# A change to a kernel

A Trainium2 kernel in raw Bass. Each change is traced through the code before it is run; then its result is given, and at the end why.

## The inputs

From the reference program:

~~~python
kernel_name = 'mk_conv_preact_d2_conv_nchw64_r2_238195'
~~~

The reference program's inputs, by name, type and shape:

~~~text
x: float32 [4, 32, 128, 128]
L0_conv_W_in: float32 [255, 32]
L0_conv_W_dw: float32 [85, 1, 3, 3]
L0_conv_fft_weight: float32 [85, 1, 1, 8, 5]
L0_conv_W_out: float32 [32, 85]
L1_conv_W_in: float32 [255, 32]
L1_conv_W_dw: float32 [85, 1, 3, 3]
L1_conv_fft_weight: float32 [85, 1, 1, 8, 5]
L1_conv_W_out: float32 [32, 85]
~~~

## The kernel

This version passes the check below.

~~~python
from contextlib import ExitStack
import numpy as np
import concourse.bass as bass
import concourse.mybir as mybir
F32 = mybir.dt.float32
F16 = mybir.dt.float16
I32 = mybir.dt.int32
ALU = mybir.AluOpType
ACT = mybir.ActivationFunctionType
AX = mybir.AxisListType
RMAX = bass.bass_isa.ReduceOp.max
LAYERS = 2
B, C, H, W = 4, 32, 128, 128
HID = 85
P = 8
TH, TW = 8, 16
PIX = TH * TW
STRIPS = H // TH
TPS = W // TW
POS = STRIPS * TPS
SC = TH * (W + 2)
SW = TH * W
GC = B * HID
XS = 16.0
WS = 32.0
BS = 256.0
SS = XS * WS
UNROLL = 2 * TPS
EPS = 1e-5
MAIN, REST = 0, 1
PASSES = [(MAIN, -1), (MAIN, 0), (MAIN, 1), (MAIN, -1), (MAIN, 0), (MAIN, 1), (REST, -1), (REST, 1)]
NPASS = len(PASSES)
TAPS = 14
GROUPS = [[(0, -1, 0), (0, 0, 0), (0, 1, 0), (1, 0, 0)], [(1, -1, 0), (1, 1, 0), (1, -1, 1), (1, 1, 1)]]
def build(nc, x_in, w_in, w_dw, w_fft, w_out, basis, eye16, eye32, fold, y_out):
    ctx = ExitStack()
    with ctx:
        def sb(name, shape, dt=F32):
            return ctx.enter_context(nc.sbuf_tensor(name, shape, dt))
        def sem(name):
            return ctx.enter_context(nc.semaphore(name))
        x = sb("x", [128, H + 2, W])
        xn = sb("xn", [128, 2, TH + 2, W])
        parts = [sb(f"parts{i}", [128, 2, 3, SC], F16) for i in range(2)]
        stack = [sb(f"stack{i}", [128, 2, B, SC], F16) for i in range(2)]
        bas = sb("bas", [128, 4, 128], F16)
        id16 = sb("id16", [128, 128], F16)
        id32 = sb("id32", [128, 128])
        fold_sb = sb("fold_sb", [P * (P // 2 + 1), 128])
        win = sb("win", [128, 3 * HID])
        wdw = sb("wdw", [128, 9 * HID])
        fft = sb("fft", [P * (P // 2 + 1), HID])
        v32 = sb("v32", [128, 9, HID])
        vh = sb("vh", [128, 9, HID], F16)
        vl = sb("vl", [128, 9, HID], F16)
        wh = sb("wh", [128, 3 * HID], F16)
        wl = sb("wl", [128, 3 * HID], F16)
        amax = sb("amax", [128, 3])
        amaxr = sb("amaxr", [128, 3])
        m2 = sb("m2", [128, 2])
        p2 = sb("p2", [128, 2])
        ip2 = sb("ip2", [128, 2])
        cw = [sb(f"cw{i}", [128, NPASS, HID], F16) for i in range(LAYERS)]
        gw = [sb(f"gw{i}", [128, 2, HID], F16) for i in range(LAYERS)]
        fw = [sb(f"fw{i}", [128, 2, GC], F16) for i in range(LAYERS)]
        weff = [sb(f"weff{i}", [128, HID]) for i in range(LAYERS)]
        wo = [sb(f"wo{i}", [HID, C]) for i in range(LAYERS)]
        gsc = [sb(f"gsc{i}", [128, 1]) for i in range(LAYERS)]
        osc = [sb(f"osc{i}", [128, 1]) for i in range(LAYERS)]
        st = sb("st", [128, 2 * STRIPS, 6])
        mv = sb("mv", [128, 2])
        ve = sb("ve", [128, 1])
        sd = sb("sd", [128, 1])
        nr = sb("nr", [128, 4])
        rstd = sb("rstd", [128, 1])
        xt = sb("xt", [128, 2, 256], F16)
        fh = sb("fh", [128, 2, 128], F16)
        fl = sb("fl", [128, 2, 128], F16)
        g = sb("g", [128, 2, GC])
        y32 = sb("y32", [128, 2, GC])
        yh = sb("yh", [128, 2, GC], F16)
        yl = sb("yl", [128, 2, GC], F16)
        f = sb("f", [128, 2, GC])
        ft = sb("ft", [HID, 2, B * 128])
        def bank(name):
            return ctx.enter_context(nc.psum_tensor(name, [128, 512], F32))
        ps_s = [bank("ps_s0"), bank("ps_s1")]
        ps_g, ps_xt, ps_x, ps_z, ps_ft, ps_o = (bank(n) for n in ("ps_g", "ps_xt", "ps_x", "ps_z", "ps_ft", "ps_o"))
        s_const = sem("s_const")
        s_w = [sem(f"s_w{i}") for i in range(LAYERS)]
        s_wo = sem("s_wo")
        s_x = [sem(f"s_x{i}") for i in range(STRIPS)]
        s_zero = sem("s_zero")
        s_amax = sem("s_amax")
        s_all = sem("s_all")
        s_fold = sem("s_fold")
        s_chain = sem("s_chain")
        s_v = sem("s_v")
        s_tap = sem("s_tap")
        s_cw = sem("s_cw")
        s_var = sem("s_var")
        s_sd = sem("s_sd")
        s_xn = sem("s_xn")
        s_xh = sem("s_xh")
        s_xl = sem("s_xl")
        s_stk = [sem("s_stk0"), sem("s_stk1")]
        s_xtp = sem("s_xtp")
        s_xt = sem("s_xt")
        s_fp = sem("s_fp")
        s_fh = sem("s_fh")
        s_fl = sem("s_fl")
        s_z = sem("s_z")
        s_y = sem("s_y")
        s_yh = sem("s_yh")
        s_yl = sem("s_yl")
        s_gate = sem("s_gate")
        s_gelu = sem("s_gelu")
        s_s = sem("s_s")
        s_f = sem("s_f")
        s_ftp = sem("s_ftp")
        s_ft = sem("s_ft")
        s_o = sem("s_o")
        s_res = sem("s_res")
        s_out = sem("s_out")
        block = ctx.enter_context(nc.Block())
        def need(eng, semaphore, value):
            if not isinstance(value, int) or value > 0:
                eng.wait_ge(semaphore, value)
        LEAD = 4
        FIRST = 4
        ITERS = (POS - LEAD - FIRST) // UNROLL
        TAIL = FIRST + ITERS * UNROLL
        def schedule(eng, step):
            for i in range(-LEAD, FIRST):
                step(i, 0, True)
            with eng.Fori(0, ITERS) as it:
                for i in range(FIRST, FIRST + UNROLL):
                    step(i, it, False)
            for i in range(TAIL, POS + 2):
                step(i, 0, True)
        def live(i, offset, edge):
            return not edge or 0 <= i + offset < POS
        def staged(i):
            return i // TPS + 2, i % TPS - 4
        def store(sp, s):
            sp.wait_ge(s_res, (LAYERS - 1) * POS + (s + 1) * TPS)
            sp.dma_start(y_out[:, s * SW:(s + 1) * SW], x[:, 1 + TH * s:1 + TH * s + TH, :].rearrange("p r w -> p (r w)")).then_inc(s_out, 16)
        @block.sync
        def _(sp):
            def load_weights(l):
                if l:
                    sp.wait_ge(s_cw, l)
                for b in range(B):
                    sp.dma_start(win[C * b:C * b + C, :], w_in[l]).then_inc(s_w[l], 16)
                sp.dma_start(wdw[:, :], w_dw[l].partition_broadcast(128)).then_inc(s_w[l], 16)
                sp.dma_start(fft[:, :], w_fft[l]).then_inc(s_w[l], 16)
            load_weights(0)
            sp.dma_start(fold_sb[:, :], fold).then_inc(s_const, 16)
            sp.dma_start(bas[:, :, :], basis).then_inc(s_const, 16)
            sp.dma_start(id16[:, :], eye16).then_inc(s_const, 16)
            sp.dma_start(id32[:, :], eye32).then_inc(s_const, 16)
            for s in range(STRIPS):
                sp.dma_start(x[:, 1 + TH * s:1 + TH * s + TH, :].rearrange("p r w -> p (r w)"), x_in[:, s * SW:(s + 1) * SW]).then_inc(s_x[s], 16)
            for l in range(LAYERS):
                sp.dma_start(wo[l][:, :], w_out[l]).then_inc(s_wo, 16)
            load_weights(1)
            for l in range(LAYERS):
                for s in range(STRIPS):
                    need(sp, s_s, l * POS + (s - 1) * TPS)
                    sp.wait_ge(s_xh, 3 * (l * STRIPS + s + 1))
                    sp.wait_ge(s_xl, 3 * (l * STRIPS + s + 1))
                    for kind in (MAIN, REST):
                        for k, (part, dy, dx) in enumerate(GROUPS[kind]):
                            for b in range(B):
                                sp.dma_start(stack[s % 2][C * k:C * k + C, kind, b, 0:SC - TH * dx],
                                             parts[s % 2][C * b:C * b + C, part, 1 + dy, TH * dx:SC])\
                                    .then_inc(s_stk[s % 2], 16)
                    if l == LAYERS - 1 and s >= 2:
                        store(sp, s - 2)
            for s in (STRIPS - 2, STRIPS - 1):
                store(sp, s)
            sp.wait_ge(s_out, 16 * STRIPS)
        @block.tensor
        def _(pe):
            mm = nc.tensor.matmul
            pe.wait_ge(s_const, 64)
            for l in range(LAYERS):
                pe.wait_ge(s_w[l], 16 * (B + 2))
                need(pe, s_cw, l)
                mm(ps_z[:, 0:HID], fold_sb[:, :], fft[:, :], start=True, stop=True).then_inc(s_fold, 1)
            for l in range(LAYERS):
                pe.wait_ge(s_cw, l + 1)
                pe.wait_ge(s_tap, TAPS * (l + 1))
                pe.wait_ge(s_wo, 16 * LAYERS)
                base = l * POS
                def step(i, it, edge, l=l, base=base):
                    n = base + i + UNROLL * it
                    sk = stack[(i // TPS) % 2]
                    s = ps_s[i % 2]
                    def conv(b):
                        for m, (kind, dx) in enumerate(PASSES):
                            col = TH * (1 + TW * (i % TPS) + dx)
                            pix = sk[:, kind, b, col:col + PIX]
                            mm(s[:, HID * b:HID * (b + 1)], pix, cw[l][:, m, :],
                               start=(b == 0 and m == 0), stop=False)
                            if m == 1:
                                for part in range(2):
                                    gate = mm(ps_g[:, HID * b:HID * (b + 1)], pix, gw[l][:, part, :],
                                              start=(b == 0 and part == 0), stop=(b == B - 1 and part == 1))
                        if b == B - 1:
                            gate.then_inc(s_gate, 1)
                    if live(i, 0, edge):
                        if i % TPS == 0:
                            strips = l * (STRIPS // 2) + i // UNROLL + 1 + it
                            pe.wait_ge(s_stk[(i // TPS) % 2], strips * 16 * 8 * B)
                        need(pe, s_f, n - 1)
                        need(pe, s_gelu, n)
                        conv(0)
                    if live(i, 4, edge):
                        if (i + 4) % TPS == 0:
                            strips = l * STRIPS + (i + 4) // TPS + 1 + 2 * it
                            pe.wait_ge(s_xh, 3 * strips)
                            pe.wait_ge(s_xl, 3 * strips)
                        need(pe, s_xt, n + 4)
                        col = TH * (1 + TW * ((i + 4) % TPS))
                        for part in range(2):
                            t = mm(ps_xt[:, 128 * part:128 * part + 128],
                                   parts[((i + 4) // TPS) % 2][:, part, 1, col:col + PIX], id16[:, :],
                                   start=(part == 0), stop=(part == 1))
                        t.then_inc(s_xtp, 1)
                    if live(i, 0, edge):
                        conv(1)
                    if live(i, 3, edge):
                        k = (i + 3) % 2
                        need(pe, s_xt, n + 4)
                        need(pe, s_fh, n + 3)
                        need(pe, s_fl, n + 3)
                        mm(ps_x[:, 0:128], xt[:, k, 0:128], bas[:, 0, :], start=True, stop=False)
                        mm(ps_x[:, 0:128], xt[:, k, 0:128], bas[:, 1, :], start=False, stop=False)
                        mm(ps_x[:, 0:128], xt[:, k, 128:256], bas[:, 0, :], start=False, stop=True).then_inc(s_fp, 1)
                    if live(i, 0, edge):
                        conv(2)
                    if live(i, 2, edge):
                        k = i % 2
                        need(pe, s_fh, n + 3)
                        need(pe, s_fl, n + 3)
                        need(pe, s_y, n + 2)
                        mm(ps_z[:, 0:GC], fh[:, k, :], fw[l][:, 0, :], start=True, stop=False)
                        mm(ps_z[:, 0:GC], fh[:, k, :], fw[l][:, 1, :], start=False, stop=False)
                        mm(ps_z[:, 0:GC], fl[:, k, :], fw[l][:, 0, :], start=False, stop=True).then_inc(s_z, 1)
                    if live(i, 0, edge):
                        conv(3)
                        k = i % 2
                        need(pe, s_yh, n + 1)
                        mm(s[:, 0:GC], bas[:, 2, :], yh[:, k, :], start=False, stop=False)
                        mm(s[:, 0:GC], bas[:, 3, :], yh[:, k, :], start=False, stop=False)
                        need(pe, s_yl, n + 1)
                        mm(s[:, 0:GC], bas[:, 2, :], yl[:, k, :], start=False, stop=True).then_inc(s_s, 1)
                    if live(i, -1, edge):
                        k = (i - 1) % 2
                        need(pe, s_f, n)
                        need(pe, s_ft, n - 1)
                        for b in range(B):
                            t = nc.tensor.transpose(ps_ft[0:HID, b * 128:(b + 1) * 128],
                                                    f[:, k, HID * b:HID * (b + 1)], id32[:, :])
                        t.then_inc(s_ftp, 1)
                    if live(i, -2, edge):
                        k = i % 2
                        need(pe, s_ft, n - 1)
                        need(pe, s_res, n - 2)
                        for b in range(B):
                            o = mm(ps_o[C * b:C * b + C, 0:128], wo[l][:, :], ft[:, k, b * 128:(b + 1) * 128],
                                   start=True, stop=True)
                        o.then_inc(s_o, 1)
                schedule(pe, step)
        @block.scalar
        def _(act):
            for l in range(LAYERS):
                base = l * POS
                act.wait_ge(s_var, l + 1)
                nc.scalar.activation(sd[:, :], ve[:, :], ACT.Sqrt).then_inc(s_sd, 1)
                if l == 0:
                    act.wait_ge(s_zero, 6)
                def hi_part(s, it, dy, l=l):
                    act.wait_ge(s_xn, l * STRIPS + s + 2 * it + 1)
                    if dy == -1:
                        need(act, s_stk[s % 2], (l * (STRIPS // 2) + s // 2 + it) * 16 * 8 * B)
                        need(act, s_xtp, l * POS + (s - 1 + 2 * it) * TPS)
                    nc.scalar.activation(
                        parts[s % 2][:, 0, 1 + dy, TH:TH + SW].rearrange("p (w r) -> p w r", r=TH),
                        xn[:, s % 2, 1 + dy:1 + dy + TH, :].rearrange("p r w -> p w r"),
                        ACT.Copy).then_inc(s_xh, 1)
                for dy in (-1, 0, 1):
                    hi_part(0, 0, dy)
                def step(i, it, edge, l=l, base=base):
                    n = base + i + UNROLL * it
                    if live(i, 4, edge):
                        need(act, s_xtp, n + 5)
                        need(act, s_fp, n + 3)
                        nc.scalar.activation(xt[:, i % 2, :], ps_xt[:, 0:256], ACT.Copy).then_inc(s_xt, 1)
                    if live(i, 3, edge):
                        need(act, s_fp, n + 4)
                        need(act, s_z, n + 2)
                        nc.scalar.activation(fh[:, (i + 3) % 2, :], ps_x[:, 0:128], ACT.Copy,
                                             scale=1.0 / BS).then_inc(s_fh, 1)
                    if live(i, 0, edge):
                        need(act, s_gate, n + 1)
                        need(act, s_f, n - 1)
                        nc.scalar.activation(g[:, i % 2, :], ps_g[:, 0:GC], ACT.Gelu,
                                             scale=gsc[l][:, 0:1]).then_inc(s_gelu, 1)
                    if live(i, 2, edge):
                        need(act, s_y, n + 3)
                        need(act, s_s, n + 1)
                        nc.scalar.activation(yh[:, i % 2, :], y32[:, i % 2, :], ACT.Copy).then_inc(s_yh, 1)
                    if live(i, -1, edge):
                        need(act, s_ftp, n)
                        need(act, s_o, n - 2)
                        nc.scalar.activation(ft[:, (i - 1) % 2, :], ps_ft[0:HID, 0:B * 128],
                                             ACT.Copy).then_inc(s_ft, 1)
                    s, k = staged(i)
                    if 0 <= k < 3 and (not edge or s < STRIPS):
                        hi_part(s, it, k - 1)
                act.wait_ge(s_cw, l + 1)
                schedule(act, step)
        @block.gpsimd
        def _(pool):
            for l in range(LAYERS):
                pool.wait_ge(s_amax, l + 1)
                nc.gpsimd.partition_all_reduce(amaxr[:, :], amax[:, :], 128, RMAX).then_inc(s_all, 1)
                pool.wait_ge(s_v, l + 1)
                for m0, part in ((0, vh), (3, vl)):
                    for k, (_, dy, _) in enumerate(GROUPS[MAIN]):
                        rows = slice(C * k, C * k + C)
                        nc.gpsimd.tensor_copy(cw[l][rows, m0:m0 + 3, :],
                                              part[rows, 3 * dy + 3:3 * dy + 6, :]).then_inc(s_tap, 1)
                for m in (6, 7):
                    for k, (_, dy, gx) in enumerate(GROUPS[REST]):
                        tap = PASSES[m][1] + gx
                        if abs(tap) > 1:
                            continue
                        rows = slice(C * k, C * k + C)
                        nc.gpsimd.tensor_copy(cw[l][rows, m, :], vh[rows, 3 * dy + 3 + tap + 1, :]).then_inc(s_tap, 1)
                pool.wait_ge(s_tap, TAPS * (l + 1))
            for l in range(LAYERS):
                base = l * POS
                def step(i, it, edge, base=base):
                    n = base + i + UNROLL * it
                    if live(i, 2, edge):
                        k = i % 2
                        need(pool, s_yh, n + 3)
                        need(pool, s_s, n + 1)
                        nc.gpsimd.tensor_tensor(yl[:, k, :], y32[:, k, :], yh[:, k, :],
                                                ALU.subtract).then_inc(s_yl, 1)
                schedule(pool, step)
        @block.vector
        def _(dve):
            links = [0]
            v = nc.vector
            def link(ins):
                links[0] += 1
                ins.then_inc(s_chain, 1)
                dve.wait_ge(s_chain, links[0])
            for i in range(2):
                v.memset(parts[i][:, :, :, 0:TH], 0.0).then_inc(s_zero, 1)
                v.memset(parts[i][:, :, :, SC - TH:SC], 0.0).then_inc(s_zero, 1)
                v.memset(stack[i][:, REST, :, SC - TH:SC], 0.0).then_inc(s_zero, 1)
            v.memset(x[:, 0, :], 0.0)
            v.memset(x[:, H + 1, :], 0.0)
            def prepare(l):
                v.memset(cw[l][:, :, :], 0.0)
                v.memset(gw[l][:, :, :], 0.0)
                v.memset(fw[l][:, :, :], 0.0)
                link(v.memset(amax[:, :], 0.0))
                dve.wait_ge(s_w[l], 16 * (B + 2))
                v.tensor_reduce(amax[:, 0:1], win[:, :], AX.X, ALU.max, apply_absolute_value=True)
                v.tensor_reduce(amax[:, 1:2], wdw[:, :], AX.X, ALU.max, apply_absolute_value=True)
                v.tensor_reduce(amax[0:40, 2:3], fft[:, :], AX.X, ALU.max,
                                apply_absolute_value=True).then_inc(s_amax, 1)
                dve.wait_ge(s_all, l + 1)
                v.tensor_scalar(m2[:, 0:1], amaxr[:, 0:1], 1e-30, None, ALU.max)
                link(v.scalar_tensor_tensor(m2[:, 1:2], amaxr[:, 1:2], 1e-30, amaxr[:, 2:3], ALU.max, ALU.max))
                link(v.tensor_scalar(p2[:, :].bitcast(I32), m2[:, :].bitcast(I32), 0x7F800000, None,
                                     ALU.bitwise_and))
                link(v.reciprocal(ip2[:, :], p2[:, :]))
                v.tensor_scalar(gsc[l][:, :], p2[:, 0:1], 1.0 / SS, None, ALU.mult)
                v.tensor_scalar(osc[l][:, :], p2[:, 0:1], p2[:, 1:2], 1.0 / SS, ALU.mult, ALU.mult)
                v.tensor_scalar(win[:, :], win[:, :], ip2[:, 0:1], WS, ALU.mult, ALU.mult)
                link(v.tensor_scalar(wdw[:, :], wdw[:, :], ip2[:, 1:2], None, ALU.mult))
                dve.wait_ge(s_fold, l + 1)
                v.tensor_scalar(weff[l][:, :], ps_z[:, 0:HID], ip2[:, 1:2], 1.0 / BS, ALU.mult, ALU.mult)
                v.tensor_copy(wh[:, :], win[:, :])
                link(v.tensor_tensor(v32[:, :, :], wdw[:, :].rearrange("p (t o) -> p t o", t=9),
                                     win[:, None, 0:HID].broadcast_to([128, 9, HID]), ALU.mult))
                v.tensor_tensor(wl[:, :], win[:, :], wh[:, :], ALU.subtract)
                link(v.tensor_copy(vh[:, :, :], v32[:, :, :]))
                v.tensor_tensor(vl[:, :, :], v32[:, :, :], vh[:, :, :], ALU.subtract).then_inc(s_v, 1)
                for part, src in enumerate((wh, wl)):
                    for group in (1, 3):
                        rows = slice(C * group, C * group + C)
                        v.tensor_copy(gw[l][rows, part, :], src[rows, 2 * HID:3 * HID])
                    for b in range(B):
                        rows = slice(C * b, C * b + C)
                        last = v.tensor_copy(fw[l][rows, part, HID * b:HID * b + HID], src[rows, HID:2 * HID])
                last.then_inc(s_cw, 1)
            def strip_stats(s, it=0):
                for h in range(2):
                    row = 1 + TH * s + TH // 2 * h + 2 * TH * it
                    last = v.bn_stats(st[:, bass.ds(2 * s + h + 4 * it, 1), :].rearrange("p a b -> p (a b)"),
                                      x[:, bass.ds(row, TH // 2), :].rearrange("p r w -> p (r w)"))
                return last
            prepare(0)
            for s in range(STRIPS):
                dve.wait_ge(s_x[s], 16)
                last = strip_stats(s)
            link(last)
            for l in range(LAYERS):
                base = l * POS
                link(v.bn_aggr(mv[:, :], st[:, :, :].rearrange("p a b -> p (a b)")))
                link(v.tensor_scalar(ve[:, :], mv[:, 1:2], EPS, None, ALU.add))
                v.memset(nr[:, 3:4], 0.0).then_inc(s_var, 1)
                dve.wait_ge(s_sd, l + 1)
                link(v.reciprocal(nr[:, 0:1], sd[:, :]))
                link(v.tensor_scalar(nr[:, 1:2], nr[:, 0:1], nr[:, 0:1], ve[:, 0:1], ALU.mult, ALU.mult))
                link(v.tensor_scalar(nr[:, 2:3], nr[:, 1:2], -0.5, 1.5, ALU.mult, ALU.add))
                link(v.tensor_scalar(rstd[:, :], nr[:, 2:3], nr[:, 0:1], XS, ALU.mult, ALU.mult))
                for row in (0, H + 1):
                    last = v.tensor_scalar(x[:, row, :], x[:, row, :], 0.0, mv[:, 0:1], ALU.mult, ALU.add)
                link(last)
                def norm(s, it, l=l):
                    need(dve, s_xl, 3 * (l * STRIPS + s - 1 + 2 * it))
                    v.tensor_scalar(xn[:, s % 2, :, :], x[:, bass.ds(TH * s + 2 * TH * it, TH + 2), :], mv[:, 0:1],
                                    rstd[:, 0:1], ALU.subtract, ALU.mult).then_inc(s_xn, 1)
                def lo_part(s, it, dy, l=l):
                    dve.wait_ge(s_xh, 3 * (l * STRIPS + s + 2 * it) + dy + 2)
                    part = parts[s % 2][:, :, 1 + dy, TH:TH + SW].rearrange("p a (w r) -> p a w r", r=TH)
                    v.tensor_tensor(part[:, 1], xn[:, s % 2, 1 + dy:1 + dy + TH, :].rearrange("p r w -> p w r"),
                                    part[:, 0], ALU.subtract).then_inc(s_xl, 1)
                norm(0, 0)
                for dy in (-1, 0, 1):
                    lo_part(0, 0, dy)
                if l == 0:
                    prepare(1)
                def step(i, it, edge, l=l, base=base):
                    n = base + i + UNROLL * it
                    if live(i, -1, edge):
                        k = (i - 1) % 2
                        need(dve, s_s, n)
                        need(dve, s_gelu, n)
                        if l + 1 < LAYERS and i % TPS == 2:
                            need(dve, s_res, n - 2)
                        need(dve, s_ftp, n - 2)
                        v.tensor_tensor(f[:, k, :], ps_s[k][:, 0:GC], g[:, k, :], ALU.mult).then_inc(s_f, 1)
                        if l + 1 < LAYERS and i % TPS == 2 and i > TPS:
                            strip_stats(i // TPS - 1, it)
                    if live(i, 3, edge):
                        k = (i + 3) % 2
                        need(dve, s_fh, n + 4)
                        need(dve, s_z, n + 2)
                        v.scalar_tensor_tensor(fl[:, k, :], ps_x[:, 0:128], 1.0 / BS, fh[:, k, :],
                                               ALU.mult, ALU.subtract).then_inc(s_fl, 1)
                    if live(i, 2, edge):
                        k = i % 2
                        need(dve, s_z, n + 3)
                        need(dve, s_yl, n + 1)
                        v.tensor_tensor(y32[:, k, :].rearrange("p (b o) -> p b o", b=B),
                                        ps_z[:, 0:GC].rearrange("p (b o) -> p b o", b=B),
                                        weff[l][:, None, :].broadcast_to([128, B, HID]),
                                        ALU.mult).then_inc(s_y, 1)
                    if live(i, -2, edge):
                        q = i - 2
                        need(dve, s_o, n - 1)
                        xv = x[:, bass.ds(1 + TH * (q // TPS) + 2 * TH * it, TH),
                               TW * (q % TPS):TW * (q % TPS) + TW].rearrange("p r w -> p w r")
                        v.scalar_tensor_tensor(xv, ps_o[:, 0:128].rearrange("p (w r) -> p w r", r=TH),
                                               osc[l][:, 0:1], xv, ALU.mult, ALU.add).then_inc(s_res, 1)
                    s, k = staged(i)
                    if k >= 0 and (not edge or s < STRIPS):
                        if k == 0:
                            norm(s, it)
                        else:
                            lo_part(s, it, k - 2)
                schedule(dve, step)
                if l + 1 < LAYERS:
                    dve.wait_ge(s_res, base + POS)
                    link(strip_stats(STRIPS - 1))
def fourier():
    yy, xx = np.meshgrid(np.arange(P), np.arange(P), indexing="ij")
    comps, sources, seen = [], [], set()
    for kh in range(P):
        for kw in range(P // 2 + 1):
            if (kh, kw) in seen:
                continue
            mirror = ((-kh) % P, (-kw) % P)
            seen |= {(kh, kw), mirror}
            theta = 2 * np.pi * (kh * yy + kw * xx) / P
            src = [(kh, kw), mirror] if kw in (0, P // 2) else [(kh, kw)]
            if mirror == (kh, kw):
                comps.append(np.cos(theta) / P)
                sources.append(src[:1])
            else:
                for wave in (np.cos(theta), np.sin(theta)):
                    comps.append(wave * np.sqrt(2) / P)
                    sources.append(src)
    assert len(comps) == P * P
    return np.stack([c.reshape(-1) for c in comps], 1), sources
def constants():
    basis, sources = fourier()
    full = np.zeros((PIX, PIX))
    for pix in range(PIX):
        c, r = divmod(pix, TH)
        full[pix, (c // P) * P * P:(c // P + 1) * P * P] = basis[r * P + c % P]
    full *= BS
    packed = np.zeros((128, 4, 128), np.float16)
    for k, m in enumerate((full, full.T)):
        packed[:, 2 * k] = m.astype(np.float16)
        packed[:, 2 * k + 1] = (m - packed[:, 2 * k].astype(np.float64)).astype(np.float16)
    fold = np.zeros((P * (P // 2 + 1), 128), np.float32)
    for k, src in enumerate(sources):
        for kh, kw in src:
            fold[kh * (P // 2 + 1) + kw, [k, P * P + k]] += 1.0 / len(src)
    return {"basis": packed, "eye16": np.eye(128, dtype=np.float16), "eye32": np.eye(128, dtype=np.float32),
            "fold": fold}
def kernel(**inputs):
    import concourse.bacc as bacc
    from concourse.bass_utils import run_bass_kernel_spmd
    arrays = {"x": np.ascontiguousarray(np.asarray(inputs["x"]).reshape(B * C, H * W))}
    for l in range(LAYERS):
        raw = {k: np.asarray(inputs[f"L{l}_conv_{k}"]) for k in ("W_in", "W_dw", "fft_weight", "W_out")}
        arrays[f"w_in{l}"] = np.ascontiguousarray(raw["W_in"].T)
        arrays[f"w_dw{l}"] = np.ascontiguousarray(raw["W_dw"].reshape(HID, 9).T.reshape(9 * HID))
        arrays[f"w_fft{l}"] = np.ascontiguousarray(raw["fft_weight"].reshape(HID, -1).T)
        arrays[f"w_out{l}"] = np.ascontiguousarray(raw["W_out"].T)
    arrays.update(constants())
    nc = bacc.Bacc("TRN2", target_bir_lowering=False, num_devices=1)
    ap = {k: nc.dram_tensor("in_" + k, a.shape, mybir.dt.from_np(a.dtype), kind="ExternalInput").ap()
          for k, a in arrays.items()}
    y = nc.dram_tensor("out_y", (B * C, H * W), F32, kind="ExternalOutput").ap()
    per_layer = [[ap[f"{k}{l}"] for l in range(LAYERS)] for k in ("w_in", "w_dw", "w_fft", "w_out")]
    build(nc, ap["x"], *per_layer, ap["basis"], ap["eye16"], ap["eye32"], ap["fold"], y)
    got = run_bass_kernel_spmd(nc, [{"in_" + k: a for k, a in arrays.items()}], core_ids=[0])
    return got.results[0]["out_y"].reshape(B, C, H, W)
~~~

## The check

Each version is built for the chip and then run in the instruction-level simulator with its race detector on. The run must end, and the outputs must be finite and agree with the reference within bounds. A version can fail by a data race, a semaphore race, a deadlock, NaN or inf, wrong values, a read of memory that it has not written, or a refusal by the build. The simulator fills memory that was never written with NaN and refuses most reads of bytes that still belong to an earlier tile.

## Change 1, to the kernel above

~~~diff
--- before.py
+++ after.py
@@ -21,6 +21,7 @@
 SC = TH * (W + 2)
 SW = TH * W
 GC = B * HID
+HC = GC // 2
 XS = 16.0
 WS = 32.0
 BS = 256.0
@@ -30,6 +31,7 @@
 MAIN, REST = 0, 1
 PASSES = [(MAIN, -1), (MAIN, 0), (MAIN, 1), (MAIN, -1), (MAIN, 0), (MAIN, 1), (REST, -1), (REST, 1)]
 NPASS = len(PASSES)
+COPIES = 12
 TAPS = 14
 GROUPS = [[(0, -1, 0), (0, 0, 0), (0, 1, 0), (1, 0, 0)], [(1, -1, 0), (1, 1, 0), (1, -1, 1), (1, 1, 1)]]
 def build(nc, x_in, w_in, w_dw, w_fft, w_out, basis, eye16, eye32, fold, y_out):
@@ -62,15 +64,15 @@
         ip2 = sb("ip2", [128, 2])
         cw = [sb(f"cw{i}", [128, NPASS, HID], F16) for i in range(LAYERS)]
         gw = [sb(f"gw{i}", [128, 2, HID], F16) for i in range(LAYERS)]
-        fw = [sb(f"fw{i}", [128, 2, GC], F16) for i in range(LAYERS)]
-        weff = [sb(f"weff{i}", [128, HID]) for i in range(LAYERS)]
+        fw = [sb(f"fw{i}", [128, 2, HC], F16) for i in range(LAYERS)]
+        weff = [sb(f"weff{i}", [128, HC]) for i in range(LAYERS)]
         wo = [sb(f"wo{i}", [HID, C]) for i in range(LAYERS)]
         gsc = [sb(f"gsc{i}", [128, 1]) for i in range(LAYERS)]
         osc = [sb(f"osc{i}", [128, 1]) for i in range(LAYERS)]
         st = sb("st", [128, 2 * STRIPS, 6])
         mv = sb("mv", [128, 2])
         ve = sb("ve", [128, 1])
-        sd = sb("sd", [128, 1])
+        power = sb("power", [128, 1])
         nr = sb("nr", [128, 4])
         rstd = sb("rstd", [128, 1])
         xt = sb("xt", [128, 2, 256], F16)
@@ -84,8 +86,8 @@
         ft = sb("ft", [HID, 2, B * 128])
         def bank(name):
             return ctx.enter_context(nc.psum_tensor(name, [128, 512], F32))
-        ps_s = [bank("ps_s0"), bank("ps_s1")]
-        ps_g, ps_xt, ps_x, ps_z, ps_ft, ps_o = (bank(n) for n in ("ps_g", "ps_xt", "ps_x", "ps_z", "ps_ft", "ps_o"))
+        ps_s, ps_g, ps_xt, ps_x, ps_ft, ps_o = (bank(n) for n in ("ps_s", "ps_g", "ps_xt", "ps_x", "ps_ft", "ps_o"))
+        ps_z = ctx.enter_context(nc.psum_tensor("ps_z", [128, 2, 512], F32))
         s_const = sem("s_const")
         s_w = [sem(f"s_w{i}") for i in range(LAYERS)]
         s_wo = sem("s_wo")
@@ -97,13 +99,19 @@
         s_chain = sem("s_chain")
         s_v = sem("s_v")
         s_tap = sem("s_tap")
+        s_scaled = sem("s_scaled")
+        s_v32 = sem("s_v32")
+        s_wh = sem("s_wh")
+        s_wl = sem("s_wl")
+        s_vh = sem("s_vh")
         s_cw = sem("s_cw")
         s_var = sem("s_var")
-        s_sd = sem("s_sd")
+        s_root = sem("s_root")
+        s_power = sem("s_power")
         s_xn = sem("s_xn")
         s_xh = sem("s_xh")
         s_xl = sem("s_xl")
-        s_stk = [sem("s_stk0"), sem("s_stk1")]
+        s_stk = [[sem(f"s_stk{i}_{b}") for b in range(B)] for i in range(2)]
         s_xtp = sem("s_xtp")
         s_xt = sem("s_xt")
         s_fp = sem("s_fp")
@@ -142,6 +150,16 @@
             return not edge or 0 <= i + offset < POS
         def staged(i):
             return i // TPS + 2, i % TPS - 4
+        def load_stacks(eng, l, s, images):
+            need(eng, s_s, l * POS + (s - 1) * TPS)
+            eng.wait_ge(s_xh, 3 * (l * STRIPS + s + 1))
+            eng.wait_ge(s_xl, 3 * (l * STRIPS + s + 1))
+            for b in images:
+                for kind in (MAIN, REST):
+                    for k, (part, dy, dx) in enumerate(GROUPS[kind]):
+                        eng.dma_start(stack[s % 2][C * k:C * k + C, kind, b, 0:SC - TH * dx],
+                                      parts[s % 2][C * b:C * b + C, part, 1 + dy, TH * dx:SC])\
+                            .then_inc(s_stk[s % 2][b], 16)
         def store(sp, s):
             sp.wait_ge(s_res, (LAYERS - 1) * POS + (s + 1) * TPS)
             sp.dma_start(y_out[:, s * SW:(s + 1) * SW], x[:, 1 + TH * s:1 + TH * s + TH, :].rearrange("p r w -> p (r w)")).then_inc(s_out, 16)
@@ -149,7 +167,9 @@
         def _(sp):
             def load_weights(l):
                 if l:
-                    sp.wait_ge(s_cw, l)
+                    sp.wait_ge(s_wl, l)
+                    sp.wait_ge(s_fold, l)
+                    sp.wait_ge(s_wh, l)
                 for b in range(B):
                     sp.dma_start(win[C * b:C * b + C, :], w_in[l]).then_inc(s_w[l], 16)
                 sp.dma_start(wdw[:, :], w_dw[l].partition_broadcast(128)).then_inc(s_w[l], 16)
@@ -166,15 +186,7 @@
             load_weights(1)
             for l in range(LAYERS):
                 for s in range(STRIPS):
-                    need(sp, s_s, l * POS + (s - 1) * TPS)
-                    sp.wait_ge(s_xh, 3 * (l * STRIPS + s + 1))
-                    sp.wait_ge(s_xl, 3 * (l * STRIPS + s + 1))
-                    for kind in (MAIN, REST):
-                        for k, (part, dy, dx) in enumerate(GROUPS[kind]):
-                            for b in range(B):
-                                sp.dma_start(stack[s % 2][C * k:C * k + C, kind, b, 0:SC - TH * dx],
-                                             parts[s % 2][C * b:C * b + C, part, 1 + dy, TH * dx:SC])\
-                                    .then_inc(s_stk[s % 2], 16)
+                    load_stacks(sp, l, s, range(B // 2) if s == 0 else range(B))
                     if l == LAYERS - 1 and s >= 2:
                         store(sp, s - 2)
             for s in (STRIPS - 2, STRIPS - 1):
@@ -186,22 +198,21 @@
             pe.wait_ge(s_const, 64)
             for l in range(LAYERS):
                 pe.wait_ge(s_w[l], 16 * (B + 2))
-                need(pe, s_cw, l)
-                mm(ps_z[:, 0:HID], fold_sb[:, :], fft[:, :], start=True, stop=True).then_inc(s_fold, 1)
-            for l in range(LAYERS):
-                pe.wait_ge(s_cw, l + 1)
+                need(pe, s_wl, l)
+                mm(ps_x[:, 0:HID], fold_sb[:, :], fft[:, :], start=True, stop=True).then_inc(s_fold, 1)
+            for l in range(LAYERS):
+                pe.wait_ge(s_cw, COPIES * (l + 1))
                 pe.wait_ge(s_tap, TAPS * (l + 1))
                 pe.wait_ge(s_wo, 16 * LAYERS)
                 base = l * POS
                 def step(i, it, edge, l=l, base=base):
                     n = base + i + UNROLL * it
                     sk = stack[(i // TPS) % 2]
-                    s = ps_s[i % 2]
                     def conv(b):
                         for m, (kind, dx) in enumerate(PASSES):
                             col = TH * (1 + TW * (i % TPS) + dx)
                             pix = sk[:, kind, b, col:col + PIX]
-                            mm(s[:, HID * b:HID * (b + 1)], pix, cw[l][:, m, :],
+                            mm(ps_s[:, HID * b:HID * (b + 1)], pix, cw[l][:, m, :],
                                start=(b == 0 and m == 0), stop=False)
                             if m == 1:
                                 for part in range(2):
@@ -210,12 +221,19 @@
                         if b == B - 1:
                             gate.then_inc(s_gate, 1)
                     if live(i, 0, edge):
-                        if i % TPS == 0:
-                            strips = l * (STRIPS // 2) + i // UNROLL + 1 + it
-                            pe.wait_ge(s_stk[(i // TPS) % 2], strips * 16 * 8 * B)
-                        need(pe, s_f, n - 1)
+                        need(pe, s_f, n)
                         need(pe, s_gelu, n)
-                        conv(0)
+                        for b in range(B):
+                            if i % TPS == 0:
+                                strips = l * (STRIPS // 2) + i // UNROLL + 1 + it
+                                pe.wait_ge(s_stk[(i // TPS) % 2][b], strips * 16 * 8)
+                            conv(b)
+                        k = i % 2
+                        need(pe, s_yh, n + 1)
+                        mm(ps_s[:, 0:GC], bas[:, 2, :], yh[:, k, :], start=False, stop=False)
+                        mm(ps_s[:, 0:GC], bas[:, 3, :], yh[:, k, :], start=False, stop=False)
+                        need(pe, s_yl, n + 1)
+                        mm(ps_s[:, 0:GC], bas[:, 2, :], yl[:, k, :], start=False, stop=True).then_inc(s_s, 1)
                     if live(i, 4, edge):
                         if (i + 4) % TPS == 0:
                             strips = l * STRIPS + (i + 4) // TPS + 1 + 2 * it
@@ -228,8 +246,6 @@
                                    parts[((i + 4) // TPS) % 2][:, part, 1, col:col + PIX], id16[:, :],
                                    start=(part == 0), stop=(part == 1))
                         t.then_inc(s_xtp, 1)
-                    if live(i, 0, edge):
-                        conv(1)
                     if live(i, 3, edge):
                         k = (i + 3) % 2
                         need(pe, s_xt, n + 4)
@@ -238,24 +254,17 @@
                         mm(ps_x[:, 0:128], xt[:, k, 0:128], bas[:, 0, :], start=True, stop=False)
                         mm(ps_x[:, 0:128], xt[:, k, 0:128], bas[:, 1, :], start=False, stop=False)
                         mm(ps_x[:, 0:128], xt[:, k, 128:256], bas[:, 0, :], start=False, stop=True).then_inc(s_fp, 1)
-                    if live(i, 0, edge):
-                        conv(2)
                     if live(i, 2, edge):
                         k = i % 2
                         need(pe, s_fh, n + 3)
                         need(pe, s_fl, n + 3)
                         need(pe, s_y, n + 2)
-                        mm(ps_z[:, 0:GC], fh[:, k, :], fw[l][:, 0, :], start=True, stop=False)
-                        mm(ps_z[:, 0:GC], fh[:, k, :], fw[l][:, 1, :], start=False, stop=False)
-                        mm(ps_z[:, 0:GC], fl[:, k, :], fw[l][:, 0, :], start=False, stop=True).then_inc(s_z, 1)
-                    if live(i, 0, edge):
-                        conv(3)
-                        k = i % 2
-                        need(pe, s_yh, n + 1)
-                        mm(s[:, 0:GC], bas[:, 2, :], yh[:, k, :], start=False, stop=False)
-                        mm(s[:, 0:GC], bas[:, 3, :], yh[:, k, :], start=False, stop=False)
-                        need(pe, s_yl, n + 1)
-                        mm(s[:, 0:GC], bas[:, 2, :], yl[:, k, :], start=False, stop=True).then_inc(s_s, 1)
+                        for m, (x_part, w_part) in enumerate(((fh, 0), (fh, 1), (fl, 0))):
+                            for half in range(2):
+                                rows = slice(64 * half, 64 * half + 64)
+                                z = mm(ps_z[:, half, 0:HC], x_part[rows, k, :], fw[l][rows, w_part, :],
+                                       start=(m == 0), stop=(m == 2))
+                        z.then_inc(s_z, 1)
                     if live(i, -1, edge):
                         k = (i - 1) % 2
                         need(pe, s_f, n)
@@ -275,16 +284,33 @@
                 schedule(pe, step)
         @block.scalar
         def _(act):
+            def arrange(l):
+                act.wait_ge(s_scaled, l + 1)
+                nc.scalar.activation(wh[:, :], win[:, :], ACT.Copy).then_inc(s_wh, 1)
+                need(act, s_tap, TAPS * l)
+                act.wait_ge(s_v32, l + 1)
+                nc.scalar.activation(vh[:, :, :], v32[:, :, :], ACT.Copy).then_inc(s_vh, 1)
+                act.wait_ge(s_wl, l + 1)
+                act.wait_ge(s_wh, l + 1)
+                for part, src in enumerate((wh, wl)):
+                    for group in (1, 3):
+                        rows = slice(C * group, C * group + C)
+                        nc.scalar.activation(gw[l][rows, part, :], src[rows, 2 * HID:3 * HID],
+                                             ACT.Copy).then_inc(s_cw, 1)
+                    for b in range(B):
+                        rows = slice(C * b, C * b + C)
+                        nc.scalar.activation(fw[l][rows, part, HID * (b % 2):HID * (b % 2) + HID],
+                                             src[rows, HID:2 * HID], ACT.Copy).then_inc(s_cw, 1)
+            arrange(0)
             for l in range(LAYERS):
                 base = l * POS
-                act.wait_ge(s_var, l + 1)
-                nc.scalar.activation(sd[:, :], ve[:, :], ACT.Sqrt).then_inc(s_sd, 1)
                 if l == 0:
                     act.wait_ge(s_zero, 6)
                 def hi_part(s, it, dy, l=l):
                     act.wait_ge(s_xn, l * STRIPS + s + 2 * it + 1)
                     if dy == -1:
-                        need(act, s_stk[s % 2], (l * (STRIPS // 2) + s // 2 + it) * 16 * 8 * B)
+                        for b in range(B):
+                            need(act, s_stk[s % 2][b], (l * (STRIPS // 2) + s // 2 + it) * 16 * 8)
                         need(act, s_xtp, l * POS + (s - 1 + 2 * it) * TPS)
                     nc.scalar.activation(
                         parts[s % 2][:, 0, 1 + dy, TH:TH + SW].rearrange("p (w r) -> p w r", r=TH),
@@ -320,10 +346,13 @@
                     s, k = staged(i)
                     if 0 <= k < 3 and (not edge or s < STRIPS):
                         hi_part(s, it, k - 1)
-                act.wait_ge(s_cw, l + 1)
+                if l == 0:
+                    arrange(1)
                 schedule(act, step)
         @block.gpsimd
         def _(pool):
+            nc.gpsimd.memset(power[:, :], -0.5).then_inc(s_power, 1)
+            pool.wait_ge(s_power, 1)
             for l in range(LAYERS):
                 pool.wait_ge(s_amax, l + 1)
                 nc.gpsimd.partition_all_reduce(amaxr[:, :], amax[:, :], 128, RMAX).then_inc(s_all, 1)
@@ -343,6 +372,9 @@
                 pool.wait_ge(s_tap, TAPS * (l + 1))
             for l in range(LAYERS):
                 base = l * POS
+                pool.wait_ge(s_var, l + 1)
+                nc.gpsimd.tensor_tensor(nr[:, 0:1], ve[:, :], power[:, :], ALU.pow).then_inc(s_root, 1)
+                load_stacks(pool, l, 0, range(B // 2, B))
                 def step(i, it, edge, base=base):
                     n = base + i + UNROLL * it
                     if live(i, 2, edge):
@@ -384,24 +416,21 @@
                 link(v.reciprocal(ip2[:, :], p2[:, :]))
                 v.tensor_scalar(gsc[l][:, :], p2[:, 0:1], 1.0 / SS, None, ALU.mult)
                 v.tensor_scalar(osc[l][:, :], p2[:, 0:1], p2[:, 1:2], 1.0 / SS, ALU.mult, ALU.mult)
-                v.tensor_scalar(win[:, :], win[:, :], ip2[:, 0:1], WS, ALU.mult, ALU.mult)
+                v.tensor_scalar(win[:, :], win[:, :], ip2[:, 0:1], WS, ALU.mult, ALU.mult).then_inc(s_scaled, 1)
+                dve.wait_ge(s_scaled, l + 1)
                 link(v.tensor_scalar(wdw[:, :], wdw[:, :], ip2[:, 1:2], None, ALU.mult))
+                v.tensor_tensor(v32[:, :, :], wdw[:, :].rearrange("p (t o) -> p t o", t=9),
+                                win[:, None, 0:HID].broadcast_to([128, 9, HID]), ALU.mult).then_inc(s_v32, 1)
                 dve.wait_ge(s_fold, l + 1)
-                v.tensor_scalar(weff[l][:, :], ps_z[:, 0:HID], ip2[:, 1:2], 1.0 / BS, ALU.mult, ALU.mult)
-                v.tensor_copy(wh[:, :], win[:, :])
-                link(v.tensor_tensor(v32[:, :, :], wdw[:, :].rearrange("p (t o) -> p t o", t=9),
-                                     win[:, None, 0:HID].broadcast_to([128, 9, HID]), ALU.mult))
-                v.tensor_tensor(wl[:, :], win[:, :], wh[:, :], ALU.subtract)
-                link(v.tensor_copy(vh[:, :, :], v32[:, :, :]))
+                for h in range(2):
+                    v.tensor_scalar(weff[l][:, HID * h:HID * h + HID], ps_x[:, 0:HID], ip2[:, 1:2], 1.0 / BS,
+                                    ALU.mult, ALU.mult)
+                dve.wait_ge(s_wh, l + 1)
+                need(dve, s_cw, COPIES * l)
+                v.tensor_tensor(wl[:, :], win[:, :], wh[:, :], ALU.subtract).then_inc(s_wl, 1)
+                dve.wait_ge(s_vh, l + 1)
+                need(dve, s_tap, TAPS * l)
                 v.tensor_tensor(vl[:, :, :], v32[:, :, :], vh[:, :, :], ALU.subtract).then_inc(s_v, 1)
-                for part, src in enumerate((wh, wl)):
-                    for group in (1, 3):
-                        rows = slice(C * group, C * group + C)
-                        v.tensor_copy(gw[l][rows, part, :], src[rows, 2 * HID:3 * HID])
-                    for b in range(B):
-                        rows = slice(C * b, C * b + C)
-                        last = v.tensor_copy(fw[l][rows, part, HID * b:HID * b + HID], src[rows, HID:2 * HID])
-                last.then_inc(s_cw, 1)
             def strip_stats(s, it=0):
                 for h in range(2):
                     row = 1 + TH * s + TH // 2 * h + 2 * TH * it
@@ -416,10 +445,8 @@
             for l in range(LAYERS):
                 base = l * POS
                 link(v.bn_aggr(mv[:, :], st[:, :, :].rearrange("p a b -> p (a b)")))
-                link(v.tensor_scalar(ve[:, :], mv[:, 1:2], EPS, None, ALU.add))
-                v.memset(nr[:, 3:4], 0.0).then_inc(s_var, 1)
-                dve.wait_ge(s_sd, l + 1)
-                link(v.reciprocal(nr[:, 0:1], sd[:, :]))
+                v.tensor_scalar(ve[:, :], mv[:, 1:2], EPS, None, ALU.add).then_inc(s_var, 1)
+                dve.wait_ge(s_root, l + 1)
                 link(v.tensor_scalar(nr[:, 1:2], nr[:, 0:1], nr[:, 0:1], ve[:, 0:1], ALU.mult, ALU.mult))
                 link(v.tensor_scalar(nr[:, 2:3], nr[:, 1:2], -0.5, 1.5, ALU.mult, ALU.add))
                 link(v.tensor_scalar(rstd[:, :], nr[:, 2:3], nr[:, 0:1], XS, ALU.mult, ALU.mult))
@@ -449,7 +476,7 @@
                         if l + 1 < LAYERS and i % TPS == 2:
                             need(dve, s_res, n - 2)
                         need(dve, s_ftp, n - 2)
-                        v.tensor_tensor(f[:, k, :], ps_s[k][:, 0:GC], g[:, k, :], ALU.mult).then_inc(s_f, 1)
+                        v.tensor_tensor(f[:, k, :], ps_s[:, 0:GC], g[:, k, :], ALU.mult).then_inc(s_f, 1)
                         if l + 1 < LAYERS and i % TPS == 2 and i > TPS:
                             strip_stats(i // TPS - 1, it)
                     if live(i, 3, edge):
@@ -462,10 +489,8 @@
                         k = i % 2
                         need(dve, s_z, n + 3)
                         need(dve, s_yl, n + 1)
-                        v.tensor_tensor(y32[:, k, :].rearrange("p (b o) -> p b o", b=B),
-                                        ps_z[:, 0:GC].rearrange("p (b o) -> p b o", b=B),
-                                        weff[l][:, None, :].broadcast_to([128, B, HID]),
-                                        ALU.mult).then_inc(s_y, 1)
+                        v.tensor_tensor(y32[:, k, :].rearrange("p (h o) -> p h o", h=2), ps_z[:, :, 0:HC],
+                                        weff[l][:, None, :].broadcast_to([128, 2, HC]), ALU.mult).then_inc(s_y, 1)
                     if live(i, -2, edge):
                         q = i - 2
                         need(dve, s_o, n - 1)
~~~

### Trace

1. The diff, in order.
 - Constants: `HC = 170`, `COPIES = 12`.
 - SBUF: `fw` and `weff` become HC wide; `sd` is replaced by `power`.
 - PSUM: one `ps_s` bank; `ps_z` is [128, 2, 512].
 - Semaphores: adds s_scaled, s_v32, s_wh, s_wl, s_vh, s_root, s_power; s_sd goes; s_stk becomes [2][B].
 - `load_stacks` is used by sync, and by gpsimd for images 2 and 3 of strip 0.
 - sync: layer-1 weight loads wait on s_wl, s_fold, s_wh.
 - tensor: fold goes into `ps_x`; the four convs run together ahead of the transposes; z runs in two row halves.
 - scalar: `arrange`; Sqrt removed.
 - gpsimd: memset of `power`, then `pow` in the second layer loop.
 - vector: copies moved out of `prepare`; waits `s_root`; `f` reads `ps_s`; `y32` reads two banks.

2. PSUM space. ps_s, ps_g, ps_xt, ps_x, ps_ft, ps_o are 6 banks, and ps_z has 2 x 2 KiB = 2 banks. The sum is 8 of 8, which fits. SBUF shrinks in `fw`.

3. Z halves: may two row tiles collide in a bank? `ps_z[:, half, 0:HC]` puts half 0 in one bank and half 1 in the next, 170 columns each. Each half opens with `start=(m == 0)` in its own bank. Image b sits at rows 32b and columns `HID * (b % 2)`; rows 0-63 give images 0 and 1, rows 64-127 images 2 and 3. `y32` reshaped by h=2 restores columns 0..339. `weff` holds HID twice, for 170 columns. The values agree.

4. Weight preparation, layer 0. `link(v.memset(amax...))` follows the cw, gw and fw memsets. `s_scaled` rises after `win` is scaled, and scalar writes `wh` (s_wh = 1). Vector waits s_scaled itself, finishes `wdw`, writes `v32` (s_v32 = 1), reads `ps_x` after s_fold, and waits s_wh before `wl`. Scalar writes `vh` after s_v32; vector waits s_vh before `vl`, which also carries v32's completion. Scalar's copies number 2 x (2 + 4) = 12 = COPIES. Nothing here waits on a later event: s_amax 1, s_all 1, s_v 1 are all reached.

5. Layer-1 reload of win, wdw, fft. sync waits s_wl 1, s_fold 1, s_wh 1. Readers of `win` are the `wh` copy, v32 and wl; v32 and the weff reads precede wl on vector, whose queue is strict FIFO. The fold of layer 1 needs `s_wl` 1, which comes after the weff reads of `ps_x`. No unordered pair was found.

6. Single `ps_s`: does the steady loop close? tensor at step i needs s_f n, which vector gives as its first act of step i from s_s n and s_gelu n, both of step i-1. s_yh n+1 and s_yl n+1 come from step i-2. For n = 5: s_f 5 needs s_s 5, from tensor's step 4. The transposes at step i then release scalar's `s_xtp, n + 5`. The pipeline itself closes.

7. Stack semaphores. Each [slot][b] gets 8 DMAs x 16 = 128 per strip; tensor waits `strips * 16 * 8` per image, matching. With strip 0 split over two issuers, each image still has one issuer within that strip.

8. The new position of the root. Vector's layer loop, l = 0, after `prepare(0)` and the statistics, increments s_var to 1 and then executes `dve.wait_ge(s_root, l + 1)`, i.e. s_root >= 1. The only increment is gpsimd's `nc.gpsimd.tensor_tensor(nr[:, 0:1], ...).then_inc(s_root, 1)`, in gpsimd's second `for l in range(LAYERS)`. What must gpsimd finish before reaching it?

9. gpsimd by hand. It writes `power` and waits s_power 1. First loop, l = 0: s_amax >= 1 (from `prepare(0)`), all-reduce, s_v >= 1, 14 copies, s_tap >= 14. First loop, l = 1: `pool.wait_ge(s_amax, 2)`. That loop still covers both layers and finishes before the second loop begins.

10. Who raises s_amax to 2? Only `prepare(l)` increments it, once per call, on the `fft` reduction. `prepare(0)` is the call before the strips; the second is `if l == 0: prepare(1)`, which stands after `norm(0, 0)` and the three `lo_part` calls in vector's layer loop, hence after the s_root wait. No hunk touches its place.

11. The cycle: vector holds at s_root >= 1 with s_root = 0; gpsimd holds at s_amax >= 2 with s_amax = 1. Before the change the same gpsimd wait was harmless, because vector waited on s_sd from scalar, which did not pass through gpsimd. Could another engine break the cycle? Scalar, after `arrange(0)`, waits s_xn 1, which `norm(0, 0)` would give. tensor runs both folds, since s_w[1] fills and s_wl is 1, then stops at step -4 on s_xh 3. sync issues the layer-1 loads and stops on s_xh 3. None increments s_root or s_amax.

12. Remaining places. The `pow` operands are two fp32 [128, 1] SBUF tensors, with no PSUM involved; the Trainium skill does not say whether this operation is accepted on GpSimd. `ve` is ordered by s_var and `power` by s_power. Layer 1's `vh` and `vl` rewrites wait on s_tap 14, and `wl` on s_cw 12.

13. Forecast. Steps 2 to 7 show sound counts and no race before the stall. Steps 8 to 11 give a circular wait between vector and gpsimd that every schedule meets, before the first strip is normalised. The small remaining doubt is a build refusal of `pow`. A deadlock is expected.

Verdict before the run: it deadlocks (chance of passing: 2 in 100).

### Result

The version deadlocked.

~~~text
DeadlockException: Deadlock detected!
simulate(): machine quiescent with 33 timeline(s) still parked — deadlock:
  core 0 I-1220: parked on SemWait { wait: SyncWait { sync_type: semaphore, id: 137, ant_name: Some("s_xh"), wait_mode: sem_ge_imm, wait_value: Some(3), wait_reg: None }, receive_overhead_ns: 12 }
  core 0 I-6362: parked on SemWait { wait: SyncWait { sync_type: semaphore, id: 136, ant_name: Some("s_xn"), wait_mode: sem_ge_imm, wait_value: Some(1), wait_reg: None }, receive_overhead_ns: 8 }
  core 0 I-7585: parked on SemWait { wait: SyncWait { sync_type: semaphore, id: 121, ant_name: Some("s_amax"), wait_mode: sem_ge_imm, wait_value: Some(2), wait_reg: None }, receive_overhead_ns: 35 }
[cut]
~~~

## Trying a fix

Steps 8 to 11 found this fault. I-7585 is parked on s_amax with wait value 2, gpsimd's wait of step 9; I-6362 on s_xn 1 and I-1220 on s_xh 3 are the consequences step 11 names. Layer 0's root must precede gpsimd's layer-1 preparation.

~~~diff
--- before.py
+++ after.py
@@ -354,4 +354,7 @@
             nc.gpsimd.memset(power[:, :], -0.5).then_inc(s_power, 1)
             pool.wait_ge(s_power, 1)
+            def root(l):
+                pool.wait_ge(s_var, l + 1)
+                nc.gpsimd.tensor_tensor(nr[:, 0:1], ve[:, :], power[:, :], ALU.pow).then_inc(s_root, 1)
             for l in range(LAYERS):
                 pool.wait_ge(s_amax, l + 1)
@@ -371,8 +374,10 @@
                         nc.gpsimd.tensor_copy(cw[l][rows, m, :], vh[rows, 3 * dy + 3 + tap + 1, :]).then_inc(s_tap, 1)
                 pool.wait_ge(s_tap, TAPS * (l + 1))
+                if l == 0:
+                    root(0)
             for l in range(LAYERS):
                 base = l * POS
-                pool.wait_ge(s_var, l + 1)
-                nc.gpsimd.tensor_tensor(nr[:, 0:1], ve[:, :], power[:, :], ALU.pow).then_inc(s_root, 1)
+                if l:
+                    root(l)
                 load_stacks(pool, l, 0, range(B // 2, B))
                 def step(i, it, edge, base=base):
~~~

With s_root 1 given before the wait for s_amax 2, vector normalises strip 0 and reaches `prepare(1)`, which supplies s_amax 2 and s_v 2. Layer 1's root still follows layer 0's pool steps, and its s_var 2 follows all residual updates. Stack loads are needed only at tensor step 0. The remaining risk lies in code that the stall hid: stack semaphores raised by sync and gpsimd DMAs, the single `ps_s`, and the accuracy of `pow`. The recounted waits close. Chance of passing: 87 in 100.

The patched version stopped with an error in the simulator.

~~~text
RuntimeError: Attempt to update semaphore #141 s_stk0_2 but it's being used by a software dma
~~~

### A second try, on top of the first

The first fault is gone: gpsimd passed the root, and a second fault that the stall hid now shows. The message refuses an update of semaphore #141, s_stk0_2, because a software DMA uses it. In `load_stacks`, gpsimd's DMAs for strip 0 raise `s_stk[0][2]`; for strip 2, `range(B)` makes sync's hardware DMAs raise the same semaphore. The line `load_stacks(pool, l, 0, range(B // 2, B))` set it off, and `s_stk[0][3]` has the same slip. A repair can give gpsimd's DMAs their own semaphores and split the counts: after strip 0 of layer l, gpsimd has supplied l + 1 strips and sync the rest. Tensor's waits must then use both, and scalar's can. Giving strip 0 back to sync would undo the intended split.

~~~diff
--- before.py
+++ after.py
@@ -113,4 +113,5 @@
         s_xl = sem("s_xl")
         s_stk = [[sem(f"s_stk{i}_{b}") for b in range(B)] for i in range(2)]
+        s_first = [sem(f"s_first{b}") for b in range(B // 2)]
         s_xtp = sem("s_xtp")
         s_xt = sem("s_xt")
@@ -151,4 +152,9 @@
         def staged(i):
             return i // TPS + 2, i % TPS - 4
+        def need_stack(eng, slot, b, strips, firsts):
+            if slot == 0 and b >= B // 2:
+                need(eng, s_first[b - B // 2], firsts * 16 * 8)
+                strips = strips - firsts
+            need(eng, s_stk[slot][b], strips * 16 * 8)
         def load_stacks(eng, l, s, images):
             need(eng, s_s, l * POS + (s - 1) * TPS)
@@ -156,9 +162,10 @@
             eng.wait_ge(s_xl, 3 * (l * STRIPS + s + 1))
             for b in images:
+                done = s_first[b - B // 2] if s == 0 and b >= B // 2 else s_stk[s % 2][b]
                 for kind in (MAIN, REST):
                     for k, (part, dy, dx) in enumerate(GROUPS[kind]):
                         eng.dma_start(stack[s % 2][C * k:C * k + C, kind, b, 0:SC - TH * dx],
                                       parts[s % 2][C * b:C * b + C, part, 1 + dy, TH * dx:SC])\
-                            .then_inc(s_stk[s % 2][b], 16)
+                            .then_inc(done, 16)
         def store(sp, s):
             sp.wait_ge(s_res, (LAYERS - 1) * POS + (s + 1) * TPS)
@@ -227,5 +234,5 @@
                             if i % TPS == 0:
                                 strips = l * (STRIPS // 2) + i // UNROLL + 1 + it
-                                pe.wait_ge(s_stk[(i // TPS) % 2][b], strips * 16 * 8)
+                                need_stack(pe, (i // TPS) % 2, b, strips, l + 1)
                             conv(b)
                         k = i % 2
@@ -311,5 +318,5 @@
                     if dy == -1:
                         for b in range(B):
-                            need(act, s_stk[s % 2][b], (l * (STRIPS // 2) + s // 2 + it) * 16 * 8)
+                            need_stack(act, s % 2, b, l * (STRIPS // 2) + s // 2 + it, l + (1 if s else 0))
                         need(act, s_xtp, l * POS + (s - 1 + 2 * it) * TPS)
                     nc.scalar.activation(
~~~

Each semaphore now has one kind of DMA. For images 2 and 3 in slot 0, sync supplies 7 strips per layer and gpsimd 1; tensor subtracts l + 1, scalar l before strip 0 and l + 1 later. Both waits therefore still cover all 8 DMAs of a strip. New risks are two more semaphores and scalar's register wait, whose value is 0 on its first loop pass in layer 0. Race checks and the accuracy of `pow` remain untested, but the recount finds no gap. Chance of passing: 85 in 100.

The patched version passed the check.

The run confirms that the root's place and the separate semaphores cure both faults; the patched version was not run on a chip. The split between sync and gpsimd stays. One overlap is left unused, as in change 1: gpsimd's layer-0 `load_stacks` still stands behind its layer-1 preparation, although its waits, `s_xh` and `s_xl` at 3, are met before `prepare(1)`. It could stand right after `root(0)`. No run tested the semaphore hunks alone.

## Why change 1 failed

The rule of the first fault comes from the code: each queue executes its waits in program order, and a stall is certain when each of two queues waits for an increment that stands only behind the other's wait. The same gpsimd loop passes in the original kernel because vector waited on `s_sd`, raised by scalar without gpsimd. A chip would hang too by the same lines (not run).

The second rule comes from the simulator's refusal: a semaphore in use by a software DMA may not be raised by sync's hardware DMAs. The order of the increments does not help. Tensor's wait for strip 0, and sync's wait on `s_s` before strip 2, already kept the two issuers apart in time. Before the change sync issued all the stack DMAs, so `s_stk` had one kind of DMA.

The trace in hindsight. The forecast of a deadlock was right, and steps 8 to 11 decided it. One step is false. Step 5: "Readers of `win` are the `wh` copy, v32 and wl"; the `tensor_reduce` into `amax[:, 0:1]` and the in-place scaling also read it. Both come before `s_wl`, so its conclusion stands.

Step 7 compared issuers only within a strip. For slot 0, images 2 and 3 take increments from gpsimd at strip 0 and from sync at strip 2, and the first try's run refused that. The doubt about `pow` in step 12 is settled for the build and the simulator: the patched version keeps it and passed.

To carry over. When work another engine waits for moves onto a queue, list every wait ahead of it on that queue, for all layers, and check that no such wait is met only by an instruction behind the waiter. When the work is a DMA, check also, across all strips, that its semaphore is not raised by both software and hardware DMAs.
